# A change to a kernel

A Trainium2 kernel in raw Bass. Each change is traced through the code before it is run; then its result is given, and at the end why.

## The inputs

From the reference program:

~~~python
kernel_name = 'mk_metaformer_d1_conv_nhwc256_r4_3808c6'
~~~

The reference program's inputs, by name, type and shape:

~~~text
x: float32 [4, 32, 32, 64]
L0_conv_ln_g: float32 [64]
L0_conv_ln_b: float32 [64]
L0_conv_in_proj_w: float32 [256, 64]
L0_conv_conv_w: float32 [128, 4]
L0_conv_conv_b: float32 [128]
L0_conv_x_proj_w: float32 [36, 128]
L0_conv_dt_proj_w: float32 [128, 4]
L0_conv_dt_proj_b: float32 [128]
L0_conv_A_log: float32 [128, 16]
L0_conv_D: float32 [128]
L0_conv_out_proj_w: float32 [64, 128]
L0_conv_proj_w: float32 [64, 64]
L0_conv_proj_b: float32 [64]
L0_conv_skip_scale: float32 [1]
L0_ffn_gate_w: float32 [64, 8]
L0_ffn_gate_b: float32 [8]
L0_ffn_w1: float32 [8, 64, 256]
L0_ffn_b1: float32 [8, 256]
L0_ffn_w2: float32 [8, 256, 64]
L0_ffn_b2: float32 [8, 64]
~~~

## The kernel

This version passes the check below. Parts that the changes do not touch are left out, as marked.

~~~python
from contextlib import ExitStack
import concourse.bass as bass
from concourse import mybir
ALU = mybir.AluOpType
ACT = mybir.ActivationFunctionType
AX = mybir.AxisListType.X
F32 = mybir.dt.float32
BF16 = mybir.dt.bfloat16
I32 = mybir.dt.int32
P = 128
B, H, W, C = 4, 32, 32, 64
L = H * W
T = L // P
DI = 2 * C
N = 16
R = 4
TAPS = 4
HALF = 512
E, F = 8, 256
CAP = (B * L * 5 // 4 + E - 1) // E
ET = CAP // P
LN_C_EPS, LN_EPS = 1e-6, 1e-5
R_RES, R_PRB, R_ID, ROW = C, 2 * C, 2 * C + 1, 2 * C + 2
UNITS = [(b, 0, T) for b in range(B - 1)] + [(B - 1, 0, T // 2), (B - 1, T // 2, T // 2)]
# ... lines 25 to 31 stand in the diff
    def __init__(self, eng, sem, turn, steps):
        self.eng, self.sem, self.base, self.steps, self.n = eng, sem, turn * steps, steps, 0
    def __call__(self, ins):
        self.n += 1
        assert self.n <= self.steps
        ins.then_inc(self.sem, 1)
        self.eng.wait_ge(self.sem, self.base + self.n)
    def end(self):
        assert self.n == self.steps, (self.n, self.steps)
def metaformer_layer(nc, x, ln_g, ln_b, in_proj_w, conv_w, conv_b, x_proj_w, dt_proj_w, dt_proj_b, A_log,
                     D, out_proj_w, proj_w, proj_b, skip_scale, gate_w, gate_b, w1, b1, w2, b2, out):
    x_dram = x.rearrange("b h w c -> (b h w) c").rearrange("(b t p) c -> b p t c", b=B, p=P)
    out_rows = out.rearrange("b h w c -> (b h w) c")
    out_dram = out_rows.rearrange("(b t p) c -> b p t c", b=B, p=P)
    slots_dram = nc.dram_tensor("slots", (E * CAP, ROW), F32, kind="Internal").ap()
    bc_rows = nc.dram_tensor("bc_rows", (B, 2 * N, L), F32, kind="Internal").ap()
    with ExitStack() as ctx:
        def sb(name, shape, dt=F32):
            return ctx.enter_context(nc.sbuf_tensor(name, shape, dt))
        def sem(name):
            return ctx.enter_context(nc.semaphore(name))
        Bp = ctx.enter_context(nc.psum_tensor("Bp", [P, L], F32))
        Cp = ctx.enter_context(nc.psum_tensor("Cp", [P, L], F32))
        Yp = ctx.enter_context(nc.psum_tensor("Yp", [P, L], F32))
        M0 = ctx.enter_context(nc.psum_tensor("M0", [P, HALF], F32))
        M1 = ctx.enter_context(nc.psum_tensor("M1", [P, HALF], F32))
        ident = sb("ident", [P, P])
        tri = sb("tri", [P, P], BF16)
        ones = sb("ones", [P, P], BF16)
# ... lines 61 to 73 stand in the diff
        cb = sb("cb", [P, 1])
        xbc = sb("xbc", [2 * N, P])
        xdt = sb("xdt", [R, P])
        dtw = sb("dtw", [P, R])
# ... lines 78 to 85 left out
        gfold = sb("gfold", [C, C + 1])
        skcol = sb("skcol", [P, 1])
        cen = sb("cen", [C, C])
        sk = sb("sk", [C, C])
# ... lines 90 to 96 stand in the diff
        b1c = sb("b1c", [P, 2 * E])
        b2s = sb("b2s", [P, E, C])
        tapA = sb("tapA", [P, P])
        tapB = sb("tapB", [P, P])
# ... lines 101 to 106 left out
        PW = sb("PW", [C + 1, C])
        xs_in = sb("xs_in", [P, B, T, C])
# ... lines 109 to 111 left out
        du = sb("du", [P, 2, L])
        bcs = sb("bcs", [P, 2, L])
        fs = sb("fs", [P, 6, B * T])
        fz = sb("fz", [P, B, T, C])
        xnT = sb("xnT", [P, 3, L + 3])
        small = sb("small", [P, L], mybir.dt.uint8)
        tabs = sb("tabs", [P, L])
        trel = sb("trel", [P, L])
        te = sb("te", [P, L])
        dA = sb("dA", [P, 3, L])
        h = sb("h", [P, 3, L])
        prod = sb("prod", [P, 4, L])
        csb = sb("csb", [P, CSLOTS, L])
# ... lines 125 to 148 stand in the diff
            for d in dims:
                size *= d
            flat = buf[:, :, :].rearrange("p a l -> p (a l)")[:, start:start + size]
            names = "abcd"[:len(dims)]
# ... lines 153 to 158 left out
        squares = within(prod, 0, B * T, C)
        rows4 = within(h, 0, 4, ET, ROW)
        rows3 = within(csb, 0, 3, ET, ROW)
# ... lines 162 to 168 left out
        fin = within(dA, 2 * L, ET, C).bitcast(I32)
        x_first, x_rest = sem("x_first"), sem("x_rest")
        w_first, w_in, late_in = sem("w_first"), sem("w_in"), sem("late_in")
        pool_const, pool_init = sem("pool_const"), sem("pool_init")
        taps_done = sem("taps_done")
        bc_stored = sem("bc_stored")
        b_in = [sem(f"b_in{i}") for i in range(CSLOTS)]
        c_in = [sem(f"c_in{i}") for i in range(CSLOTS)]
        conv_tr, conv_ev, w_fold, w_tr, w_ev, w_mm, w_ready, aneg_done, a_exp = map(
            sem, "conv_tr conv_ev w_fold w_tr w_ev w_mm w_ready aneg_done a_exp".split())
        n_sum, n_mean, n_xm, n_sq, n_var, n_rstd, n_z = map(sem, "n_sum n_mean n_xm n_sq n_var n_rstd n_z".split())
        (f_tr, f_top, f_mx, f_xcr, f_mz, f_zr, f_silu, f_gate, f_bc, f_row, f_dt, f_am, f_abs, f_exp, f_one, f_ln, f_sq, f_less, f_high, f_pick, f_delta, f_du) = map(sem, (
             "f_tr f_top f_mx f_xcr f_mz f_zr f_silu f_gate f_bc f_row "
# ... lines 182 to 190 stand in the diff
        e_zero, e_tr, e_xT, e_up, e_h0, e_h1, e_dn, e_y, e_yo, e_dve, e_diff = map(sem, (
            "e_zero e_tr e_xT e_up e_h0 e_h1 e_dn e_y e_yo e_dve e_diff").split())
        def at(buf, b):
            return buf[:, b % 2, :]
        def at_half(buf, b, q):
            return buf[:, b % 2, q * HALF:(q + 1) * HALF]
        def at_tiles(buf, b):
            return buf[:, bass.ds(b, 1), :, :].rearrange("p b t c -> p (b t) c")
        def over(col, n):
            return col.unsqueeze(2).broadcast_to([P, col.shape[1], n])
        def first(b):
            return isinstance(b, int) and b == 0
        def last(v):
            return v == V - 1
        def span(v):
            return slice(UNITS[v][1] * P, (UNITS[v][1] + UNITS[v][2]) * P)
        def halves(v):
            return [q for q in range(2) if UNITS[v][1] <= 4 * q < UNITS[v][1] + UNITS[v][2]]
        def quads(v):
# ... lines 210 to 215 stand in the diff
        def bank(f, stage, q):
            if stage == "norm":
                return (M0, M1)[q][:, :]
            if stage == "rows":
                return (M1 if first(f) and q == 0 else M0)[:, :]
            if not first(f):
                return (M1 if (stage, q) == ("conv", 0) else M0)[:, :]
# ... lines 223 to 225 left out
        def _(sp):
            sp.dma_start(xs_in[:, 0], x_dram[0]).then_inc(x_first, 16)
            for dst, src in ((wi[:, :, :], in_proj_w.rearrange("(h p) c -> p h c", p=P)), (cw[:, :], conv_w),
                             (gcol[:, :], ln_g.unsqueeze(1)), (bcol[:, :], ln_b.unsqueeze(1)),
                             (cb[:, :], conv_b.unsqueeze(1))):
                sp.dma_start(dst, src).then_inc(w_first, 16)
            for dst, src in ((dtb[:, :], dt_proj_b.unsqueeze(1)),
# ... lines 233 to 238 left out
                sp.dma_start(dst, src).then_inc(w_in, 16)
            sp.dma_start(xs_in[:, 1:B], x_dram[1:B].rearrange("b p t c -> p b t c")).then_inc(x_rest, 16)
            for dst, src in ((w1s[0:C, :, :], w1.rearrange("e c f -> c e f")),
                             (w2s[:, :, :, :], w2.rearrange("e (h f) c -> f e h c", h=2)),
                             (b2s[:, :, :], b2.unsqueeze(0).broadcast_to([P, E, C]))):
                sp.dma_start(dst, src).then_inc(late_in, 16)
            def store_rows(s):
                sp.wait_ge(f_row, 2 * s + 2)
                sp.dma_start(bc_rows[s], bcs[0:2 * N, s % 2, :]).then_inc(bc_stored, 16)
            def bring_B(v, n):
                k, b, c = N * v + n, UNITS[v][0], span(v)
                if k >= CSLOTS:
                    sp.wait_ge(s_mul, k - CSLOTS + 1)
                sp.dma_start(bsb[:, k % CSLOTS, c], bc_rows[b, n:n + 1, c].broadcast_to([P, c.stop - c.start])
                             ).then_inc(b_in[k % CSLOTS], 16)
            def bring_C(v, n):
                k, b, c = N * v + n, UNITS[v][0], span(v)
                if k >= CSLOTS:
# ... lines 257 to 262 stand in the diff
                bring_B(v, 0)
                bring_B(v, 1)
                for n in range(N):
                    bring_C(v, n)
                    if n + 2 < N:
# ... lines 268 to 273 stand in the diff
                             ).then_inc(e_in[e], 16)
        @block.gpsimd
        def _(pool):
            po = nc.gpsimd
            po.memset(ident[:, :], 0.0).then_inc(pool_init, 1)
            po.memset(tri[:, :], 1.0).then_inc(pool_init, 1)
# ... lines 280 to 294 stand in the diff
            pool.wait_ge(pool_init, 3)
            pool.wait_ge(fill_done, 1)
            po.affine_select(out=ident[:, :], in_=ident[:, :], compare_op=ALU.not_equal, fill=1.0, base=0,
                             pattern=[[-1, P]], channel_multiplier=1)
            po.iota(fill[:, R_ID:R_ID + 1].bitcast(I32), pattern=[[0, 1]], base=NOWHERE,
# ... lines 300 to 306 stand in the diff
            pool.wait_ge(fill_done, 2)
            po.dma_start(slots_dram.rearrange("(k p) r -> p k r", p=P),
                         fill[:, :].unsqueeze(1).broadcast_to([P, E * ET, ROW])).then_inc(b_sent, 16)
            def input_norm(k, b0, b1):
# ... lines 311 to 313 left out
                po.tensor_tensor(fs[:, 1, c], fs[:, 0, c], invC[:, 0:m], ALU.mult).then_inc(n_mean, 1)
                pool.wait_ge(n_mean, k + 1)
                po.tensor_tensor(z, xin, over(fs[:, 1, c], C), ALU.subtract).then_inc(n_xm, 1)
                pool.wait_ge(n_var, k + 1)
                link = Chain(pool, n_rstd, k, 3)
                link(po.tensor_tensor(fs[:, 3, c], fs[:, 2, c], in_scale[:, 0:m], ALU.mult))
                link(po.tensor_tensor(fs[:, 4, c], fs[:, 3, c], in_eps[:, 0:m], ALU.add))
                link(po.tensor_tensor(fs[:, 5, c], fs[:, 4, c], mhalf[:, 0:m], ALU.pow))
                link.end()
                po.tensor_tensor(z, z, over(fs[:, 5, c], C), ALU.mult).then_inc(n_z, 1)
            def scan(v, n):
# ... lines 325 to 329 left out
                po.tensor_tensor(prod[:, k % 4, c], h[:, k % 3, c], csb[:, k % CSLOTS, c], ALU.mult).then_inc(s_pP, 1)
            def front(f, n):
                if n == 13:
                    pool.wait_ge(f_ln, f + 1)
                    po.tensor_tensor(tabs[:, :], yt_free[:, :], tabs[:, :], ALU.subtract).then_inc(f_less, 1)
# ... lines 335 to 378 stand in the diff
                for k in range(ET):
                    po.indirect_dma_start(out_rows, bass.IndirectOffsetOnAxis(
                        ap=xe[e][:, k, R_ID:R_ID + 1].bitcast(I32), axis=0), yo[:, e % 2, k, :], None,
                        bounds_check=B * L - 1, oob_is_err=False).then_inc(e_out[e % 2], 16)
# ... lines 383 to 385 left out
        def _(act):
            ac = nc.scalar
            def act_set():
                ac.preload_act_table_set("natural_log_exp_and_others")
            def front(f, n):
                if n == 0:
                    if first(f):
                        act.wait_ge(w_first, 16 * 5)
                    for q in range(2):
                        act.wait_ge(f_tr, 2 * f + q + 1)
                        ac.activation(xnT[0:C, f % 3, 3 + q * HALF:3 + (q + 1) * HALF], bank(f, "norm", q)[0:C], ACT.Identity,
                                      bias=bcol[:, :], scale=gcol[:, :])
                        ac.activation(xnT[C:P, f % 3, 2 + q * HALF:2 + (q + 1) * HALF], bank(f, "norm", q)[0:C],
                                      ACT.Identity, bias=bcol[:, :], scale=gcol[:, :]).then_inc(f_top, 1)
                if first(f):
                    if n in (3, 4):
                        q = n - 3
                        act.wait_ge(f_mx, q + 1)
                        ins = ac.activation(u[:, 0, HB[q]], bank(f, "conv", q), ACT.Silu, bias=cb[:, :])
                        if q == 1:
                            ins.then_inc(f_silu, 1)
                    if n in (5, 6):
                        q = n - 5
                        act.wait_ge(f_mz, q + 1)
                        ins = ac.activation(sz[:, 0, HB[q]], bank(f, "gate", q), ACT.Silu)
# ... lines 411 to 414 left out
                else:
# ... lines 416 to 427 left out
                    if n == 7:
                        act.drain()
                        ac.activation(at(u, f), at(u, f), ACT.Silu).then_inc(f_silu, 1)
                        ac.activation(at(sz, f), at(sz, f), ACT.Silu).then_inc(f_gate, 1)
                        act_set()
                for q in range(2):
                    if n == (BC_ALONE if first(f) else 8 + q):
# ... lines 435 to 437 left out
                        ac.activation(bcs[:, f % 2, HB[q]], bank(f, "rows", q), ACT.Copy).then_inc(f_row, 1)
                if first(f) and n in (10, 11):
                    act.wait_ge(f_dt, n - 9)
                    ac.activation(tabs[:, HB[n - 10]], bank(f, "step", n - 10), ACT.Abs,
                                  bias=dtb[:, :]).then_inc(f_abs, 1)
                if first(f) and n == 11:
                    act.drain()
                    ac.activation(at(du, f), tabs[:, :], ACT.Exp, scale=-1.0).then_inc(f_exp, 1)
# ... lines 446 to 452 stand in the diff
                    ac.activation(tabs[:, HB[q]], bank(f, "step", q), ACT.Abs, bias=dtb[:, :])
                    ac.activation(trel[:, HB[q]], bank(f, "step", q), ACT.Relu, bias=dtb[:, :]).then_inc(f_am, 1)
                if not first(f) and n == 11:
                    act.drain()
                    if f >= 2:
                        act.wait_ge(s_mul, 16 * (f - 1))
                    ac.activation(at(du, f), tabs[:, :], ACT.Exp, scale=-1.0)
                    act.drain()
                    ac.activation(yt_free[:, :], at(du, f), ACT.Copy, bias=1.0)
                if not first(f) and n == 12:
# ... lines 463 to 469 stand in the diff
                    act.wait_ge(s_scan, k - 2)
                ac.activation(dA[:, k % 3, c], delta[:, c], ACT.Exp, scale=aneg[:, n:n + 1]).then_inc(s_dA, 1)
            def carry(n):
                k = N * CARRY + n
                act.wait_ge(s_scan, k + 1)
                ac.activation(hl[:, n:n + 1], h[:, k % 3, HALF - 1:HALF], ACT.Copy).then_inc(s_hl, 1)
            def inverse_root(o, nt):
                ac.activation(bs[:, o + 1, 0:nt], bs[:, o, 0:nt], ACT.Ln, scale=1.0 / C, bias=eps5[:, 0:1])
                act.drain()
                return ac.activation(bs[:, o + 2, 0:nt], bs[:, o + 1, 0:nt], ACT.Exp, scale=-0.5)
            def back(v, n):
                nt = UNITS[v][2]
                if n == 2:
                    act.wait_ge(b_op, v + 1)
                    ac.activation(sq[:, 0:nt, :], tiles(M0[:, 0:nt * C], C, nt), ACT.Square).then_inc(b_sq, 1)
                    if not last(v):
                        ac.activation(y2[:, 0:nt, :], tiles(M0[:, 0:nt * C], C, nt), ACT.Copy).then_inc(b_y2, 1)
# ... lines 487 to 492 stand in the diff
                    ac.activation(bT[:, HB[q]], M1[0:C + 1, :], ACT.Copy).then_inc(b_n2T, 1)
                if n in (8, 9) and n - 8 < nt // 4:
                    q = n - 8
                    act.wait_ge(b_tr3, quads(v) + q + 1)
                    ac.activation(bT[0:C, HB[q]], M1[0:C, :], ACT.Copy).then_inc(b_h3T, 1)
# ... lines 498 to 512 stand in the diff
                ac.activation(squares[:, b0 * T:b1 * T, :], fz[:, b0:b1].rearrange("p b t c -> p (b t) c"),
                              ACT.Square).then_inc(n_sq, 1)
            input_norm(0, 0, 1)
            for n in range(8):
                front(0, n)
            act.wait_ge(w_in, 16 * 13)
            ac.activation(aneg[:, :], alog[:, :], ACT.Exp).then_inc(a_exp, 1)
            input_norm(1, 1, B)
# ... lines 521 to 523 left out
            for v in range(V):
                act.wait_ge(f_delta, UNITS[v][0] + 1)
# ... lines 526 to 548 left out
            for e in range(E):
# ... lines 550 to 554 left out
                ac.activation(h1[:, e % 2, :], Yp[:, 0:CAP], ACT.Relu,
                              bias=b1c[:, 2 * e + 1:2 * e + 2]).then_inc(e_h1, 1)
# ... lines 557 to 559 left out
        def _(pe):
            te_ = nc.tensor
            idn = ident[:, :]
# ... lines 563 to 582 left out
            def front(f, n):
                if n == 0:
# ... lines 585 to 590 left out
                    for q in range(2):
                        for t in range(4):
                            ins = te_.transpose(bank(f, "norm", q)[0:C, t * P:(t + 1) * P], fz[:, f, 4 * q + t, :],
# ... lines 594 to 622 left out
                if n in (9, 10):
# ... lines 624 to 626 left out
                    else:
                        if q == 0:
                            pe.wait_ge(f_row, 2 * f + 2)
                        else:
                            pe.wait_ge(f_am, 2 * f - 1)
                    te_.matmul(bank(f, "step", q), wdt[:, :], at_half(u, f, q), start=True, stop=True).then_inc(f_dt, 1)
            def add_state(v, n):
                k, b = N * v + n, UNITS[v][0]
                if n == 0:
                    pe.wait_ge(b_yg, v)
                    pe.wait_ge(f_silu, b + 1)
                    for q in halves(v):
                        te_.matmul(Yp[:, HB[q]], diagD[:, :], at_half(u, b, q), start=True, stop=False,
                                   skip_group_check=True)
                pe.wait_ge(s_pP, k + 1)
                for q in halves(v):
                    ins = te_.matmul(Yp[:, HB[q]], idn, prod[:, k % 4, HB[q]], start=False, stop=(n == 15),
                                     skip_group_check=True)
                ins.then_inc(s_sum, 1)
            def back(v, n):
# ... lines 647 to 652 stand in the diff
                                   stop=False, skip_group_check=True)
                    pe.wait_ge(b_yg, v + 1)
                    for t in range(nt):
                        tok = (t0 + t) * P
                        ins = te_.matmul(M0[:, t * C:(t + 1) * C], yt[:, tok:tok + P], woT[:, :], start=False,
                                         stop=(t == nt - 1), skip_group_check=True)
                    ins.then_inc(b_op, 1)
                if n in (4, 5) and n - 4 < nq:
                    q = n - 4
                    if q == 0:
                        pe.wait_ge(b_n2, v + 1)
                    else:
                        pe.wait_ge(b_n2T, quads(v) + 1)
                    for t in range(4):
                        ins = te_.transpose(M1[0:C + 1, t * P:(t + 1) * P], n2[:, 4 * q + t, :], idn)
                    ins.then_inc(b_tr, 1)
                if n == 6:
                    pe.wait_ge(b_n2T, quads(v + 1))
                    for t in range(nt):
                        ins = te_.matmul(M1[:, t * C:(t + 1) * C], bT[:, t * P:(t + 1) * P], PW[:, :], start=True, stop=True)
                    ins.then_inc(b_pr, 1)
                if n in (8, 9) and n - 8 < nq:
                    q = n - 8
                    if q == 0:
                        pe.wait_ge(b_t1, v + 1)
# ... lines 678 to 684 stand in the diff
                    pe.wait_ge(b_h3T, quads(v + 1))
# ... lines 686 to 700 stand in the diff
            pe.wait_ge(w_fold, 1)
            other_weights()
            weight_products()
            for n in (9, 10, 8):
                front(0, n)
            for v in range(V):
                for n in range(16):
                    if v + 1 < B:
# ... lines 709 to 722 left out
            def turn(e):
# ... lines 724 to 726 left out
                for k in range(ET):
                    ins = te_.transpose(Bp[0:C, k * P:(k + 1) * P], xe[e][:, k, 0:C], idn)
                ins.then_inc(e_tr, 1)
            def up(e):
                pe.wait_ge(e_xT, e + 1)
                for k, dst in enumerate((Cp, Yp)):
                    if e:
                        pe.wait_ge((e_h0, e_h1)[k], e)
                    for c in (slice(0, HALF), slice(HALF, CAP)):
                        ins = te_.matmul(dst[:, c], w1s[:, e, k * P:(k + 1) * P], xT[:, e % 2, c], start=True,
                                         stop=True)
                    ins.then_inc(e_up, 1)
            def down(e):
# ... lines 740 to 743 left out
                for k in range(ET):
                    for i, hid in enumerate((h0, h1)):
                        ins = te_.matmul((M0, M1)[e % 2][:, k * C:(k + 1) * C], hid[:, e % 2, k * P:(k + 1) * P],
# ... lines 747 to 764 left out
        def _(dve):
            ve = nc.vector
            X = mybir.AxisListType.X
            def input_sum(k, c):
                dve.wait_ge((x_first, x_rest)[k], 16)
                ve.reduce_sum(fs[:, 0, c], xs_in[:, :, :, :].rearrange("p b t c -> p (b t) c")[:, c, :],
                              X).then_inc(n_sum, 1)
            def input_squares(k, c):
                dve.wait_ge(n_sq, k + 1)
                ve.reduce_sum(fs[:, 2, c], squares[:, c, :], X).then_inc(n_var, 1)
            def front(f, n):
                if n == 14:
                    if first(f):
                        dve.wait_ge(f_ln, 1)
# ... lines 779 to 786 stand in the diff
                    dve.wait_ge(f_high, f + 1)
                    if not first(f):
                        dve.wait_ge(s_dA, 16 * f)
                    ve.tensor_tensor(delta[:, :], trel[:, :], tabs[:, :], ALU.subtract).then_inc(f_delta, 1)
                    dve.wait_ge(f_delta, f + 1)
                    ve.tensor_tensor(Cp[:, :], delta[:, :], at(u, f), ALU.mult).then_inc(f_du, 1)
            def drive(v, n):
# ... lines 794 to 797 left out
                ve.tensor_tensor(Bp[:, :], Cp[:, :], bsb[:, k % CSLOTS, :], ALU.mult).then_inc(s_mul, 1)
# ... lines 799 to 823 left out
            def back(v, n):
                b, t0, nt = UNITS[v]
                c = span(v)
                if n == 0:
                    dve.wait_ge(s_sum, 16 * v + 16)
                    dve.wait_ge(f_gate, b + 1)
                    ve.tensor_tensor(yt[:, c], Yp[:, c], sz[:, b % 2, c], ALU.mult).then_inc(b_yg, 1)
                if n == 2:
                    dve.wait_ge(b_sq, v + 1)
                    ve.reduce_sum(bs[:, 0, 0:nt], sq[:, 0:nt, :], X).then_inc(b_var, 1)
                if n == 3 and last(v):
                    dve.wait_ge(b_rs, v + 1)
                    ve.tensor_tensor(n2[:, 0:nt, 0:C], tiles(M0[:, 0:nt * C], C, nt), over(bs[:, 2, 0:nt], C),
# ... lines 837 to 898 stand in the diff
            dve.wait_ge(w_first, 16 * 5)
            for k in range(TAPS):
                ins = ve.tensor_scalar(taps[:, k, :], wi[:, 0, :], cw[:, k:k + 1], None, ALU.mult)
            ins.then_inc(taps_done, 1)
            input_squares(0, one)
            dve.wait_ge(conv_tr, 1)
            for dst, src in ((tapA[:, :], Cp[:, 0:128]), (tapB[:, :], Cp[:, 128:256]), (wzT[:, :], Cp[0:C, 256:384])):
                ins = ve.tensor_copy(dst, src)
            ins.then_inc(conv_ev, 1)
            dve.wait_ge(w_in, 16 * 13)
            dve.wait_ge(pool_const, 1)
            ve.tensor_scalar(gfold[:, 0:C], ident[0:C, 0:C], gcol[:, :], None, ALU.mult)
            ve.tensor_copy(gfold[:, C:C + 1], bcol[:, :])
            ve.tensor_scalar(diagD[:, :], ident[:, :], Dcol[:, :], None, ALU.mult)
            ve.tensor_scalar(cgw[:, 0:C], ident[0:C, 0:C], -1.0 / C, None, ALU.add)
            ve.tensor_scalar(cen[:, :], ident[0:C, 0:C], -1.0 / C, None, ALU.add).then_inc(w_fold, 1)
            dve.wait_ge(w_fold, 1)
            ve.tensor_scalar(sk[:, :], cen[:, :], skcol[0:C, :], None, ALU.mult)
            input_sum(1, rest_of_x)
            dve.wait_ge(w_tr, 1)
            for dst, src in ((bcT[:, :, :], Bp[:, 384:416].unsqueeze(1).broadcast_to([P, 4, 2 * N])), (dtwT[:, :], Bp[0:R, 512:640]),
                             (pwT[:, :], Bp[0:C, 704:768]), (b1c[:, :], Bp[:, 768:784])):
                ins = ve.tensor_copy(dst, src)
            ins.then_inc(w_ev, 1)
# ... lines 923 to 929 stand in the diff
            for q in range(2):
                dve.wait_ge(f_abs, q + 1)
                ve.tensor_scalar(trel[:, HB[q]], bank(0, "step", q), dtb[:, :], 0.0, ALU.add, ALU.max)
            input_squares(1, rest_of_x)
            dve.wait_ge(f_exp, 1)
            ve.tensor_scalar(h[:, 0, :], at(du, 0), 1.0, None, ALU.add).then_inc(f_one, 1)
            dve.wait_ge(f_one, 1)
            ve.tensor_scalar(h[:, 1, :], h[:, 0, :], -1.0, None, ALU.add)
            ve.tensor_tensor(trel[:, :], trel[:, :], at(du, 0), ALU.add).then_inc(f_high, 1)
# ... lines 939 to 941 left out
            for v in range(V):
                dve.wait_ge(f_du, UNITS[v][0] + 1)
# ... lines 944 to 957 left out
            for e in range(E):
                link = Chain(dve, e_dve, e, 4)
# ... lines 960 to 999 left out
~~~

## The check

Each version is built for the chip and then run in the instruction-level simulator with its race detector on. The run must end, and the outputs must be finite and agree with the reference within bounds. A version can fail by a data race, a semaphore race, a deadlock, NaN or inf, wrong values, a read of memory that it has not written, or a refusal by the build. The simulator fills memory that was never written with NaN and refuses most reads of bytes that still belong to an earlier tile.

## Change 1, to the kernel above

~~~diff
--- before.py
+++ after.py
@@ -25,7 +25,6 @@
 V = len(UNITS)
 CARRY = V - 2
 NOWHERE = 1 << 20
-CG_W = C + E
 BC_ALONE = 16
 CSLOTS = 4
 class Chain:
@@ -61,13 +60,12 @@
         revc = sb("revc", [P, T, E])
         revi = sb("revi", [P, T, E], I32)
         ids = sb("ids", [P, B, T], I32)
-        resets = sb("resets", [P, E, T + 1])
         mhalf = sb("mhalf", [P, B * T])
         invC = sb("invC", [P, B * T])
-        zero = sb("zero", [P, T], I32)
         in_scale = sb("in_scale", [P, B * T])
         in_eps = sb("in_eps", [P, B * T])
         eps5 = sb("eps5", [P, T])
+        edge = sb("edge", [P, 1])
         gcol = sb("gcol", [C, 1])
         bcol = sb("bcol", [C, 1])
         cw = sb("cw", [P, TAPS])
@@ -90,7 +88,8 @@
         diagD = sb("diagD", [P, P])
         gw = sb("gw", [C, E])
         gb = sb("gb", [P, E])
-        cgw = sb("cgw", [C, CG_W])
+        cgw = sb("cgw", [C, C])
+        ggw = sb("ggw", [C, E])
         w1s = sb("w1s", [P, E, F])
         w2s = sb("w2s", [P, E, 2, C])
         b1r = sb("b1r", [2 * E, P])
@@ -125,24 +124,19 @@
         bsb = sb("bsb", [P, CSLOTS, L])
         yt = sb("yt", [P, L])
         yt_free = yt
-        bs = sb("bs", [P, 28, T])
+        bs = sb("bs", [P, 25, T])
         y2 = sb("y2", [P, T, C])
         sq = sb("sq", [P, T, C])
-        cg = sb("cg", [P, T, CG_W])
+        cg = sb("cg", [P, T, C])
         hl = sb("hl", [P, N])
         n2 = sb("n2", [P, T, C + 1])
         bT = sb("bT", [C + 1, L])
-        rows = sb("rows", [P, T, ROW])
-        lgm = sb("lgm", [P, T, E])
-        lgb = sb("lgb", [P, T, E])
+        rows_ = sb("rows_", [P, 2, T, ROW])
         ld = sb("ld", [P, T, E])
         lex = sb("lex", [P, T, E])
-        lrev = sb("lrev", [P, T, E])
-        lpo = sb("lpo", [P, T, E])
-        oh = sb("oh", [P, E, T + 1], BF16)
-        before = sb("before", [P, E, T + 1], BF16)
-        chosen = sb("chosen", [P, T], I32)
-        slot = sb("slot", [P, T], I32)
+        oh = sb("oh", [P, E, T], BF16)
+        earlier = sb("earlier", [P, E, T], BF16)
+        slot = sb("slot", [P, 2, T], I32)
         fill = sb("fill", [P, ROW])
         def within(buf, start, *dims):
             size = 1
@@ -182,9 +176,10 @@
              "f_dt f_am f_abs f_exp f_one f_ln f_sq f_less f_high f_pick f_delta f_du").split())
         s_mul, s_dA, s_scan, s_pP, s_sum, s_hl = map(sem, "s_mul s_dA s_scan s_pP s_sum s_hl".split())
         (b_yg, b_op, b_sq, b_y2, b_var, b_rs, b_n2, b_tr, b_n2T, b_pr, b_t1, b_tr3, b_h3T, b_lg, b_cg, b_var3, b_rs3,
-         b_lgb, b_h3, b_ld, b_ex, b_oh, b_pos, b_idx, b_dve, b_dve2, b_dve3, b_res, b_sent) = map(sem, (
+         b_lgt, b_h3, b_ld, b_ex, b_oh, b_base, b_acc, b_pos, b_prb, b_ids, b_idx, b_dve, b_dve2, b_dve3, b_res,
+         b_sent) = map(sem, (
              "b_yg b_op b_sq b_y2 b_var b_rs b_n2 b_tr b_n2T b_pr b_t1 b_tr3 b_h3T b_lg b_cg b_var3 b_rs3 "
-             "b_lgb b_h3 b_ld b_ex b_oh b_pos b_idx b_dve b_dve2 b_dve3 b_res b_sent").split())
+             "b_lgt b_h3 b_ld b_ex b_oh b_base b_acc b_pos b_prb b_ids b_idx b_dve b_dve2 b_dve3 b_res b_sent").split())
         fill_done = sem("fill_done")
         e_in = [sem(f"e_in{e}") for e in range(E)]
         e_out = [sem(f"e_out{i}") for i in range(2)]
@@ -210,6 +205,12 @@
             return sum(UNITS[i][2] // 4 for i in range(v))
         def sent(v):
             return 16 + 16 * sum(UNITS[i][2] for i in range(v))
+        def rows(v):
+            return rows_[:, v % 2]
+        def work(i, nt):
+            return M0[:, i * T * E:i * T * E + nt * E].rearrange("p (t e) -> p t e", e=E)
+        def column(i, nt):
+            return M0[:, 6 * T * E + i * T:6 * T * E + i * T + nt]
         def tiles(psum, n, k=T):
             return psum.rearrange("p (t c) -> p t c", t=k)[:, :, 0:n]
         HB = [slice(0, HALF), slice(HALF, L)]
@@ -257,6 +258,10 @@
                     sp.wait_ge(s_pP, k - CSLOTS + 1)
                 sp.dma_start(csb[:, k % CSLOTS, c], bc_rows[b, N + n:N + n + 1, c].broadcast_to([P, c.stop - c.start])
                              ).then_inc(c_in[k % CSLOTS], 16)
+            def store_residual(v):
+                b, t0, nt = UNITS[v]
+                sp.wait_ge(b_t1, v + 1)
+                sp.dma_start(out_dram[b, :, t0:t0 + nt, :], rows(v)[:, 0:nt, R_RES:R_RES + C]).then_inc(b_res, 16)
             store_rows(0)
             for v in range(V):
                 sp.wait_ge(bc_stored, 16 * (UNITS[v][0] + 1))
@@ -268,6 +273,9 @@
                         bring_B(v, n + 2)
                     if n == 12 and v + 1 < B:
                         store_rows(v + 1)
+                    if n == 11 and v:
+                        store_residual(v - 1)
+            store_residual(V - 1)
             sp.wait_ge(b_sent, sent(V))
             for e in range(E):
                 sp.dma_start(xe[e], slots_dram[e * CAP:(e + 1) * CAP, :].rearrange("(k p) r -> p k r", p=P)
@@ -280,15 +288,14 @@
             po.memset(ones[:, :], 1.0)
             po.memset(mhalf[:, :], -0.5)
             po.memset(invC[:, :], 1.0 / C)
-            po.memset(zero[:, :], 0)
+            po.memset(edge[:, :], 255.0)
+            po.memset(earlier[:, :, :], 0.0)
             po.memset(in_scale[:, :], (1.0 + LN_EPS) / C)
             po.memset(in_eps[:, :], LN_C_EPS * LN_EPS)
             po.memset(eps5[:, :], LN_EPS)
-            po.memset(resets[:, :, :], 1.0)
             po.memset(last1[:, :], 0.0)
             po.memset(n2[:, :, C:C + 1], 1.0)
             po.memset(xnT[:, :, 0:3], 0.0)
-            po.memset(oh[:, :, 0:1], 0.0)
             po.memset(fill[:, :], 0.0).then_inc(fill_done, 1)
             po.iota(revi[:, :, :], pattern=[[0, T], [-1, E]], base=E, channel_multiplier=0)
             po.iota(ids[:, :, :], pattern=[[L, B], [P, T]], base=0, channel_multiplier=1).then_inc(pool_init, 1)
@@ -300,7 +307,6 @@
                     channel_multiplier=0).then_inc(fill_done, 1)
             po.affine_select(out=tri[:, :], in_=tri[:, :], compare_op=ALU.is_gt, fill=0.0, base=0,
                              pattern=[[1, P]], channel_multiplier=-1)
-            po.memset(resets[:, :, 0:1], 0.0)
             po.memset(last1[:, C:C + 1], 1.0)
             po.tensor_copy(revc[:, :, :], revi[:, :, :]).then_inc(pool_const, 1)
             pool.wait_ge(pool_const, 1)
@@ -335,44 +341,41 @@
                     po.tensor_tensor(trel[:, :], trel[:, :], at(du, f), ALU.add).then_inc(f_high, 1)
             def back(v, n):
                 b, t0, nt = UNITS[v]
-                if n == 4 and not last(v):
-                    pool.wait_ge(b_y2, v + 1)
-                    pool.wait_ge(b_rs, v + 1)
-                    po.tensor_tensor(n2[:, 0:nt, 0:C], y2[:, 0:nt, :], over(bs[:, 2, 0:nt], C), ALU.mult).then_inc(b_n2, 1)
-                if n == 13 and not last(v):
-                    pool.wait_ge(b_cg, quads(v + 1))
-                    pool.wait_ge(b_rs3, v + 1)
-                    po.tensor_tensor(lgm[:, 0:nt, :], cg[:, 0:nt, C:CG_W], over(bs[:, 12, 0:nt], E), ALU.mult)
-                    pool.drain()
-                    po.tensor_tensor(lgb[:, 0:nt, :], lgm[:, 0:nt, :], gb[:, :].unsqueeze(1).broadcast_to([P, nt, E]),
-                                     ALU.add).then_inc(b_lgb, 1)
-                if n == 14 and not last(v):
-                    po.tensor_copy(rows[:, 0:nt, R_ID:R_ID + 1].bitcast(I32), ids[:, b, t0:t0 + nt].unsqueeze(2))
-                    po.tensor_tensor(rows[:, 0:nt, 0:C], cg[:, 0:nt, 0:C], over(bs[:, 12, 0:nt], C),
-                                     ALU.mult).then_inc(b_h3, 1)
-                if n == 16:
-                    pool.wait_ge(b_idx, v + 1)
-                    po.tensor_tensor(slot[:, 0:nt], chosen[:, 0:nt], zero[:, 0:nt], ALU.add)
-                    pool.wait_ge(b_h3, v + 1)
-                    pool.drain()
-                    for t in range(nt):
-                        po.indirect_dma_start(slots_dram[:, :], bass.IndirectOffsetOnAxis(ap=slot[:, t:t + 1], axis=0),
-                                              rows[:, t, :], None, bounds_check=last_slot,
-                                              oob_is_err=False).then_inc(b_sent, 16)
-                    po.dma_start(out_dram[b, :, t0:t0 + nt, :], rows[:, 0:nt, R_RES:R_RES + C]).then_inc(b_res, 16)
+                if n == 13:
+                    if v:
+                        m = UNITS[v - 1][2]
+                        pool.wait_ge(b_pos, v)
+                        po.tensor_tensor(earlier[:, :, 0:m], earlier[:, :, 0:m], oh[:, :, 0:m], ALU.add).then_inc(b_acc, 1)
+                    if v >= 2:
+                        pool.wait_ge(b_sent, sent(v - 1))
+                    po.tensor_copy(rows(v)[:, 0:nt, R_ID:R_ID + 1].bitcast(I32),
+                                   ids[:, b, t0:t0 + nt].unsqueeze(2)).then_inc(b_ids, 1)
+            def scatter(v, t0, t1):
+                if t0 == 0:
+                    pool.wait_ge(b_sent, sent(v))
+                pool.wait_ge(b_idx, v + 1)
+                pool.wait_ge(b_h3, v + 1)
+                pool.wait_ge(b_prb, v + 1)
+                for t in range(t0, t1):
+                    po.indirect_dma_start(slots_dram[:, :], bass.IndirectOffsetOnAxis(ap=slot[:, v % 2, t:t + 1], axis=0),
+                                          rows(v)[:, t, :], None, bounds_check=last_slot,
+                                          oob_is_err=False).then_inc(b_sent, 16)
             last_slot = po.to_reg(E * CAP - 1)
             input_norm(0, 0, 1)
             input_norm(1, 1, B)
             for v in range(V):
                 for n in range(16):
+                    if v >= 2 and n < UNITS[v - 2][2] // 2:
+                        scatter(v - 2, 2 * n, 2 * n + 2)
                     if v:
                         back(v - 1, n)
                     if v + 1 < B:
                         front(v + 1, n)
                     scan(v, n)
-                if v:
-                    back(v - 1, 16)
-            back(V - 1, 16)
+            scatter(V - 2, 0, UNITS[V - 2][2])
+            for n in range(16):
+                back(V - 1, n)
+            scatter(V - 1, 0, UNITS[V - 1][2])
             pool.wait_ge(b_res, 16 * V)
             for e in range(E):
                 pool.wait_ge(e_yo, e + 1)
@@ -446,7 +449,9 @@
                 if first(f) and n == 12:
                     act.wait_ge(f_one, 1)
                     ac.activation(tabs[:, :], h[:, 0, :], ACT.Ln).then_inc(f_ln, 1)
-                    ac.activation(te[:, :], at(du, f), ACT.Square, scale=0.5 ** 0.5).then_inc(f_sq, 1)
+                    ac.activation(te[:, :], at(du, f), ACT.Square, scale=0.5 ** 0.5)
+                    ac.activation(small[:, :], at(du, f), ACT.Relu, scale=-255.0 * 1024.0,
+                                  bias=edge[:, :]).then_inc(f_sq, 1)
                 if not first(f) and n in (10, 11):
                     q = n - 10
                     act.wait_ge(f_dt, 2 * f + q + 1)
@@ -463,7 +468,9 @@
                     act.drain()
                     ac.activation(tabs[:, :], yt_free[:, :], ACT.Ln)
                     ac.activation(yt_free[:, :], yt_free[:, :], ACT.Copy, bias=-1.0).then_inc(f_ln, 1)
-                    ac.activation(te[:, :], at(du, f), ACT.Square, scale=0.5 ** 0.5).then_inc(f_sq, 1)
+                    ac.activation(te[:, :], at(du, f), ACT.Square, scale=0.5 ** 0.5)
+                    ac.activation(small[:, :], at(du, f), ACT.Relu, scale=-255.0 * 1024.0,
+                                  bias=edge[:, :]).then_inc(f_sq, 1)
             def decay(v, n):
                 k, c = N * v + n, span(v)
                 if k >= 3:
@@ -487,6 +494,11 @@
                 if n == 3:
                     act.wait_ge(b_var, v + 1)
                     inverse_root(0, nt).then_inc(b_rs, 1)
+                    if not last(v):
+                        act.drain()
+                        for t in range(nt):
+                            ins = ac.activation(n2[:, t, 0:C], y2[:, t, :], ACT.Copy, scale=bs[:, 2, t:t + 1])
+                        ins.then_inc(b_n2, 1)
                 if n in (5, 6) and n - 5 < nt // 4:
                     q = n - 5
                     act.wait_ge(b_tr, quads(v) + q + 1)
@@ -498,15 +510,25 @@
                 if n in (10, 11) and n - 10 < nt // 4:
                     q = n - 10
                     act.wait_ge(b_lg, quads(v) + q + 1)
-                    src = tiles(M1[:, 0:4 * CG_W], CG_W, 4)
-                    ac.activation(sq[:, 4 * q:4 * q + 4, :], src[:, :, 0:C], ACT.Square)
+                    src = tiles(M1[:, 0:4 * C], C, 4)
+                    ac.activation(sq[:, 4 * q:4 * q + 4, :], src, ACT.Square)
                     ac.activation(cg[:, 4 * q:4 * q + 4, :], src, ACT.Copy).then_inc(b_cg, 1)
                 if n == 13:
                     act.wait_ge(b_var3, v + 1)
                     inverse_root(10, nt).then_inc(b_rs3, 1)
+                    if not last(v):
+                        act.drain()
+                        if v >= 2:
+                            act.wait_ge(b_sent, sent(v - 1))
+                        for t in range(nt):
+                            ins = ac.activation(rows(v)[:, t, 0:C], cg[:, t, :], ACT.Copy, scale=bs[:, 12, t:t + 1])
+                        ins.then_inc(b_h3, 1)
                 if n == 15:
                     act.wait_ge(b_ld, v + 1)
                     ac.activation(lex[:, 0:nt, :], ld[:, 0:nt, :], ACT.Exp).then_inc(b_ex, 1)
+                    act.wait_ge(b_oh, v + 1)
+                    ac.activation(bs[:, 23, 0:nt], bs[:, 21, 0:nt], ACT.Copy, scale=-float(CAP),
+                                  bias=float(E * CAP)).then_inc(b_base, 1)
             ac.preload_act_table(ACT.Silu)
             def input_norm(k, b0, b1):
                 act.wait_ge(n_xm, k + 1)
@@ -647,6 +669,8 @@
                 b, t0, nt = UNITS[v]
                 nq = nt // 4
                 if n == 1:
+                    if v:
+                        pe.wait_ge(b_idx, v)
                     for t in range(nt):
                         tok = 3 + (t0 + t) * P
                         te_.matmul(M0[:, t * C:(t + 1) * C], xnT[0:C, b % 3, tok:tok + P], sk[:, :], start=(t == 0),
@@ -678,7 +702,7 @@
                     else:
                         pe.wait_ge(b_h3T, quads(v) + 1)
                     for t in range(4):
-                        ins = te_.transpose(M1[0:C, t * P:(t + 1) * P], rows[:, 4 * q + t, R_RES:R_RES + C], idn)
+                        ins = te_.transpose(M1[0:C, t * P:(t + 1) * P], rows(v)[:, 4 * q + t, R_RES:R_RES + C], idn)
                     ins.then_inc(b_tr3, 1)
                 if n in (10, 11) and n - 10 < nq:
                     q = n - 10
@@ -686,15 +710,31 @@
                     if q == 1:
                         pe.wait_ge(b_cg, quads(v) + 1)
                     for t in range(4):
-                        ins = te_.matmul(M1[:, t * CG_W:(t + 1) * CG_W], bT[0:C, (4 * q + t) * P:(4 * q + t + 1) * P],
+                        ins = te_.matmul(M1[:, t * C:(t + 1) * C], bT[0:C, (4 * q + t) * P:(4 * q + t + 1) * P],
                                          cgw[:, :], start=True, stop=True)
                     ins.then_inc(b_lg, 1)
+                if n == 12:
+                    if v + 2 < B:
+                        pe.wait_ge(f_am, 2 * (v + 2))
+                    for t in range(nt):
+                        ins = te_.matmul(M0[:, t * E:(t + 1) * E], bT[0:C, t * P:(t + 1) * P], ggw[:, :], start=True,
+                                         stop=True)
+                    ins.then_inc(b_lgt, 1)
                 if n == 15:
                     pe.wait_ge(b_oh, v + 1)
-                    te_.matmul(M1[:, T * E:2 * T * E], tri[:, :], oh[:, :, 1:T + 1], start=True, stop=False,
-                               skip_group_check=True)
-                    te_.matmul(M1[:, T * E:2 * T * E], ones[:, :], before[:, :, 0:T], start=False, stop=True,
-                               skip_group_check=True).then_inc(b_pos, 1)
+                    rank = M1[:, T * E:2 * T * E].rearrange("p (e t) -> p e t", e=E)
+                    te_.matmul(rank[:, :, 0:nt], tri[:, :], oh[:, :, 0:nt], start=True, stop=False, skip_group_check=True)
+                    for t in range(nt - 1):
+                        ins = te_.matmul(rank[:, :, t + 1:nt], ones[:, :],
+                                         oh[:, :, t:t + 1].broadcast_to([P, E, nt - 1 - t]), start=False,
+                                         stop=(v == 0 and t == nt - 2), skip_group_check=True)
+                    if v:
+                        pe.wait_ge(b_acc, v)
+                        for t in range(T):
+                            ins = te_.matmul(rank[:, :, 0:nt], ones[:, :],
+                                             earlier[:, :, t:t + 1].broadcast_to([P, E, nt]), start=False,
+                                             stop=(t == T - 1), skip_group_check=True)
+                    ins.then_inc(b_pos, 1)
             conv_weights()
             for n in range(7):
                 front(0, n)
@@ -779,8 +819,6 @@
                         ve.tensor_tensor(tabs[:, :], h[:, 1, :], tabs[:, :], ALU.subtract).then_inc(f_less, 1)
                     dve.wait_ge(f_less, f + 1)
                     dve.wait_ge(f_sq, f + 1)
-                    ve.tensor_scalar(small[:, :], at(du, f), 2.0 ** -10, None, ALU.is_lt)
-                    dve.drain()
                     ve.copy_predicated(tabs[:, :], small[:, :], te[:, :]).then_inc(f_pick, 1)
                 if n == 15:
                     dve.wait_ge(f_pick, f + 1)
@@ -837,62 +875,51 @@
                                      ALU.mult).then_inc(b_n2, 1)
                 if n == 7:
                     dve.wait_ge(b_pr, v + 1)
-                    dve.wait_ge(b_sent, sent(v))
-                    if v:
-                        dve.wait_ge(b_res, 16 * v)
-                    ve.tensor_tensor(rows[:, 0:nt, R_RES:R_RES + C], tiles(M1[:, 0:nt * C], C, nt),
+                    if v >= 2:
+                        dve.wait_ge(b_sent, sent(v - 1))
+                        dve.wait_ge(b_res, 16 * (v - 1))
+                    ve.tensor_tensor(rows(v)[:, 0:nt, R_RES:R_RES + C], tiles(M1[:, 0:nt * C], C, nt),
                                      xs_in[:, b, t0:t0 + nt, :], ALU.add).then_inc(b_t1, 1)
                 if n == 12:
                     dve.wait_ge(b_cg, quads(v + 1))
                     ve.reduce_sum(bs[:, 10, 0:nt], sq[:, 0:nt, :], X).then_inc(b_var3, 1)
-                if n == 13 and v == CARRY:
-                    ve.memset(oh[:, :, nt + 1:T + 1], 0.0)
+                if n == 13:
+                    link = Chain(dve, b_dve, v, 3)
+                    dve.wait_ge(b_lgt, v + 1)
+                    dve.wait_ge(b_rs3, v + 1)
+                    link(ve.tensor_tensor(work(1, nt), work(0, nt), over(bs[:, 12, 0:nt], E), ALU.mult))
+                    link(ve.tensor_tensor(work(2, nt), work(1, nt), gb[:, :].unsqueeze(1).broadcast_to([P, nt, E]), ALU.add))
+                    link(ve.tensor_reduce(bs[:, 20, 0:nt], work(2, nt), X, ALU.max))
+                    link.end()
+                    ve.tensor_tensor(work(3, nt), work(2, nt), over(bs[:, 20, 0:nt], E), ALU.is_equal)
+                    ve.tensor_tensor(ld[:, 0:nt, :], work(2, nt), over(bs[:, 20, 0:nt], E), ALU.subtract).then_inc(b_ld, 1)
                 if n == 14:
+                    link = Chain(dve, b_dve2, v, 2)
+                    dve.wait_ge(b_ld, v + 1)
+                    link(ve.tensor_tensor(work(4, nt), work(3, nt), revc[:, 0:nt, :], ALU.mult))
+                    link(ve.tensor_reduce(bs[:, 21, 0:nt], work(4, nt), X, ALU.max))
+                    link.end()
+                    if v:
+                        dve.wait_ge(b_acc, v)
+                    ve.tensor_tensor(oh[:, :, 0:nt].rearrange("p e t -> p t e"), work(4, nt),
+                                     over(bs[:, 21, 0:nt], E), ALU.is_equal).then_inc(b_oh, 1)
                     if last(v):
-                        dve.wait_ge(b_rs3, v + 1)
-                        ve.tensor_tensor(lgm[:, 0:nt, :], cg[:, 0:nt, C:CG_W], over(bs[:, 12, 0:nt], E), ALU.mult)
-                        dve.drain()
-                        ve.tensor_tensor(lgb[:, 0:nt, :], lgm[:, 0:nt, :], gb[:, :].unsqueeze(1).broadcast_to([P, nt, E]),
-                                         ALU.add).then_inc(b_lgb, 1)
-                    link = Chain(dve, b_dve, v, 3)
-                    dve.wait_ge(b_lgb, v + 1)
-                    link(ve.tensor_reduce(bs[:, 20, 0:nt], lgb[:, 0:nt, :], X, ALU.max))
-                    ve.tensor_tensor(ld[:, 0:nt, :], lgb[:, 0:nt, :], over(bs[:, 20, 0:nt], E), ALU.subtract).then_inc(b_ld, 1)
-                    dve.wait_ge(b_ld, v + 1)
-                    link(ve.scalar_tensor_tensor(lrev[:, 0:nt, :], ld[:, 0:nt, :], 0.0, revc[:, 0:nt, :], ALU.is_equal,
-                                                 ALU.mult))
-                    link(ve.tensor_reduce(bs[:, 21, 0:nt], lrev[:, 0:nt, :], X, ALU.max))
-                    link.end()
-                    link = Chain(dve, b_dve2, v, 2)
-                    link(ve.tensor_tensor(oh[:, :, 1:nt + 1].rearrange("p e t -> p t e"), lrev[:, 0:nt, :],
-                                          over(bs[:, 21, 0:nt], E), ALU.is_equal))
-                    ve.tensor_tensor_scan(before[:, :, :].rearrange("p e t -> p (e t)"),
-                                          resets[:, :, :].rearrange("p e t -> p (e t)"),
-                                          oh[:, :, :].rearrange("p e t -> p (e t)"), 0.0, ALU.mult,
-                                          ALU.add).then_inc(b_oh, 1)
-                    dve.wait_ge(b_oh, v + 1)
-                    link(ve.tensor_copy(oh[:, :, 0:1], before[:, :, T:T + 1]))
-                    link.end()
-                    if last(v):
-                        ve.tensor_tensor(rows[:, 0:nt, 0:C], cg[:, 0:nt, 0:C], over(bs[:, 12, 0:nt], C),
+                        ve.tensor_tensor(rows(v)[:, 0:nt, 0:C], cg[:, 0:nt, :], over(bs[:, 12, 0:nt], C),
                                          ALU.mult).then_inc(b_h3, 1)
                 if n == 15:
+                    link = Chain(dve, b_dve3, v, 5)
                     dve.wait_ge(b_ex, v + 1)
-                    link = Chain(dve, b_dve3, v, 7)
                     link(ve.reduce_sum(bs[:, 22, 0:nt], lex[:, 0:nt, :], X))
-                    link(ve.reciprocal(rows[:, 0:nt, R_PRB:R_PRB + 1], bs[:, 22, 0:nt].unsqueeze(2)))
-                    if last(v):
-                        ve.tensor_copy(rows[:, 0:nt, R_ID:R_ID + 1].bitcast(I32), ids[:, b, t0:t0 + nt].unsqueeze(2))
-                    link(ve.tensor_scalar(bs[:, 23, 0:nt], bs[:, 21, 0:nt], -float(CAP), float(E * CAP), ALU.mult, ALU.add))
+                    ve.reciprocal(rows(v)[:, 0:nt, R_PRB:R_PRB + 1], bs[:, 22, 0:nt].unsqueeze(2)).then_inc(b_prb, 1)
                     dve.wait_ge(b_pos, v + 1)
-                    link(ve.tensor_tensor(lpo[:, 0:nt, :], M1[:, T * E:2 * T * E].rearrange("p (e t) -> p t e", e=E)[:, 0:nt],
-                                          oh[:, :, 1:nt + 1].rearrange("p e t -> p t e"), ALU.mult))
-                    link(ve.reduce_sum(bs[:, 24, 0:nt], lpo[:, 0:nt, :], X))
-                    link(ve.tensor_scalar(bs[:, 25, 0:nt], bs[:, 24, 0:nt], float(CAP), float(2 * E * CAP), ALU.is_ge,
-                                          ALU.mult))
-                    link(ve.tensor_tensor(bs[:, 26, 0:nt], bs[:, 24, 0:nt], bs[:, 23, 0:nt], ALU.add))
+                    link(ve.tensor_tensor(work(5, nt), M1[:, T * E:2 * T * E].rearrange("p (e t) -> p t e", e=E)[:, 0:nt],
+                                          oh[:, :, 0:nt].rearrange("p e t -> p t e"), ALU.mult))
+                    link(ve.reduce_sum(column(0, nt), work(5, nt), X))
+                    link(ve.tensor_scalar(bs[:, 24, 0:nt], column(0, nt), float(CAP), float(2 * E * CAP), ALU.is_ge, ALU.mult))
+                    dve.wait_ge(b_base, v + 1)
+                    link(ve.tensor_tensor(column(1, nt), column(0, nt), bs[:, 23, 0:nt], ALU.add))
                     link.end()
-                    ve.tensor_tensor(chosen[:, 0:nt], bs[:, 26, 0:nt], bs[:, 25, 0:nt], ALU.add).then_inc(b_idx, 1)
+                    ve.tensor_tensor(slot[:, v % 2, 0:nt], column(1, nt), bs[:, 24, 0:nt], ALU.add).then_inc(b_idx, 1)
             one, rest_of_x = slice(0, T), slice(T, B * T)
             ve.memset(w1s[C:P, :, :], 0.0)
             input_sum(0, one)
@@ -923,7 +950,7 @@
             dve.wait_ge(w_mm, 1)
             ve.tensor_copy(wdt[:, :], Bp[:, 0:P])
             ve.tensor_copy(woT[:, :], Bp[:, 640:704])
-            ve.tensor_copy(cgw[:, C:CG_W], Bp[0:C, 848:848 + E])
+            ve.tensor_copy(ggw[:, :], Bp[0:C, 848:848 + E])
             ve.tensor_copy(PW[:, :], Bp[0:C + 1, 784:784 + C]).then_inc(w_ready, 1)
             dve.wait_ge(a_exp, 1)
             ve.tensor_scalar(aneg[:, :], aneg[:, :], -1.0, None, ALU.mult).then_inc(aneg_done, 1)
~~~

### Trace

1. Hunks in order.
- `CG_W`, `resets`, `zero` go; `edge`, `ggw` arrive; `cgw`, `cg` shrink to C columns; `bs` has 25 rows.
- `rows_` gets two slots by `v % 2`; `oh` and `earlier` are [P,E,T] bf16; `slot` is double.
- Semaphores `b_lgt`, `b_base`, `b_acc`, `b_prb`, `b_ids` are new; `b_lgb` goes.
- `work` and `column` are views of M0.
- SP stores residuals. Pool loses most of `back`, its `drain`, and its residual DMA; it gains the `earlier` add and `scatter`.
- ACT writes `small`, `n2`, `rows`, `bs[:, 23]`.
- PE puts gate logits in M0 at n==12 and sums ranks in M1.
- DVE routes through M0.

2. Sizes. `work(5)` spans columns 320 to 383, and `column(1)` ends at 400, inside 512. The highest `bs` row used is 24 of 25. SBUF shrinks in `resets`, `lgm`, `lgb`, `lrev`, `lpo`; `rows_` adds 8*130*4 = 4160 bytes. Growth is small, so no sum is needed.

3. Operand legality on DVE. `work(1)` takes M0 and SBUF `bs`; `work(2)` takes M0 and `gb`; `work(4)` takes M0 and `revc`; `work(5)` takes M1 and SBUF `oh`; `column(1)` takes M0 and `bs`. Each has one PSUM tensor input, within the Trainium skill's PSUM limit, and every PSUM write is fp32. Pool touches no PSUM. All legal.

4. Chain counts. n==13 makes 3 links for 3 steps, n==14 makes 2 for 2, and n==15 makes reduce, `work(5)`, `column(0)`, `tensor_scalar`, `column(1)` = 5 for 5. The asserts hold.

5. Does the M0 reuse collide with the front? Units are 0..4, with T=8 tiles for 0..2 and 4 for 3 and 4. `back(0)` runs in unit 1 beside `front(2)`. At n==12 PE waits `f_am` for 2*2 = 4, and each non-first front gives two increments, so both step reads by ACT are over. For v=2 and later no front remains. Earlier readers of M0 (ACT Square, ACT Copy, DVE n2) come before `b_n2`, which PE awaited at n==4. The next back's M0 matmul is behind `pe.wait_ge(b_idx, v)`. `front(3, 0)` in unit 2 transposes into M0 and M1 behind waits at lines 585 to 590, which are left out. M1 already had a DVE reader at n==15, but the wait itself cannot be seen.

6. Ranks. `start=True` on `rank[:, :, 0:nt]` covers every column added to later. For nt=8, t runs 0..6 adding tile t to columns t+1..7; then for v>0 all eight columns of `earlier` are added. For v=0 the stop falls at t=6. `earlier` begins at zero by memset. Pool adds `oh` of unit v-1 after `b_pos` reaches v, so PE has finished reading both; DVE overwrites `oh` only after `b_acc` reaches v, and its own read of `oh` was linked. For v=4, m=4, right for unit 3. Counts stay small integers, exact in bf16. The sums are right.

7. Cycles? DVE n==14 of v=4 needs `b_acc` 4, which Pool gives in `back(4, 13)` after `scatter(3)`, needing `b_idx` 4 from unit 3's back. That comes earlier, so no cycle. SP at n==11 of unit v waits `b_t1` v from DVE n==7; `bring_C` has reached n=11 by then. DVE n==7 at v=2 waits `sent(1)` = 144 and `b_res` 16; scatter(0) runs in unit 2 and back(2) in unit 3. Nothing circular.

8. `small`: Relu(255 - 261120x) reaches 0 at x = 2^-10, so the mask means x < 2^-10, bar values rounding to zero next to the edge, where the series and the logarithm nearly agree. `edge` is memset before Pool work that ACT later awaits through `n_xm`. Values hold.

9. `rows(v)` slots. Writers for v>=2 wait `sent(v-1)`: unit v-2's scatters are done. The residual write waits `b_res` 16*(v-1). ACT's h3 columns and Pool's id column wait the same `sent(v-1)`. WAR is closed.

10. Who orders the row's contents before the scatter reads them? The indirect DMA reads `rows(v)[:, t, :]`, all 130 columns. h3: `pool.wait_ge(b_h3, v + 1)`. Probability: `b_prb`. Residual: `b_t1`, which leads through PE and ACT to `b_h3`. Offsets: `b_idx`. The id column R_ID is written by Pool: `po.tensor_copy(rows(v)[:, 0:nt, R_ID:R_ID + 1].bitcast(I32), ...).then_inc(b_ids, 1)`. The name is new, so any wait on it must be in the diff, and no `wait_ge(b_ids, ...)` stands there. The old `pool.drain()` in front of the scatters is gone.

11. Does some other chain carry it? For v=0 the copy in unit 1 at n=13 comes before `front(2, 13)`'s `f_less` on Pool; DVE awaits `f_less` at n==14 and gives `b_idx` later, so Pool's wait on `b_idx` could cover the copy. The same goes for v=1. For v=2 no front runs in unit 3, so only `s_pP` from later scans could carry it. For v=4 the case is bare: `for n in range(16): back(V - 1, n)` issues the copy, with no Pool compute after it, then `scatter(V - 1, 0, 4)` waits `b_sent`, `b_idx`, `b_h3`, `b_prb`. `b_acc` is incremented by the instruction before the copy. None of these is caused by the copy.

12. Is Pool's program order enough? The Trainium skill's GPSIMD page says completion gates whatever waits on the instruction's semaphore and does not hold back the next Pool instruction; the descriptors come from a pair of Q7 cores, and the data is read by SDMA engines. So nothing there makes the DMA wait until the copy lands. The kernel's own `pool.wait_ge(fill_done, 2)` before the DMA of `fill` shows the needed form. Nothing orders this write and this read.

13. Remaining: `bs[:, 23]` is behind `b_base`; `ggw` is written before `w_ready`; `lex` follows `b_ex`. These close.

14. Weighing: the one open fault is the id column of `rows(v)`, written by a Pool compute and read by a DMA with no wait on `b_ids`, surest at v=4. It holds on every schedule as a missing edge, though timing might hide its values. The forecast is a data race report; the remaining doubt is whether the detector counts Pool's own order, and the unseen wait of step 5.

Verdict before the run: it fails with a data race (chance of passing: 27 in 100).

### Result

The version failed with a data race.

~~~text
RaceCondition: Single-core race (core 0)
READ(rows_) without proper synchronization with prior op WRITE(rows_) which is Pool instruction #162, but this READ is only synchronized with Pool instructions through #161. The current op is SDMA packets on SWDGE queue 0 (qPoolDynamic) engines 0,1,2,3,4,5,6,7,8,9,10,11,12,13,14,15 (#29 on engine 0).
Prior Instruction I-886 :  PL TensorCopy wait:S[b_sent]>=400 out=[dt.int32@rows__set+129:[[2080, 128], [130, 4]]] in=[dt.int32@ids_set+28:[[32, 128], [1, 4]]]  update:S[b_ids]++1
Current Instruction I-891 :  PL DMACopy wait:S[b_prb]>=5 out=[dt.float32@slots_set:[[130, 5120], [1, 130]]] in=[dt.float32@rows__set:[[2080, 128], [1, 130]], dt.int32@slot_set:[[16, 128], [1, 1]], R[Pool_val_5119_449]] queue=qPoolDynamic mode=Copy oob_is_err=False cce_op=AluOpType.bypass single_packet=False ant_dge_precooked=False  update:S[b_sent]+=16
~~~

## Trying a fix

Step 10 found this fault, and step 11 its barest case: I-886 is the id copy of v=4 (`ids` offset 28, column 129 of `rows_`, Pool #162), and I-891 is the scatter behind `b_prb>=5`, synchronized with Pool only through #161. `scatter` lacks a wait on `b_ids`.

~~~diff
--- before.py
+++ after.py
@@ -357,4 +357,5 @@
                 pool.wait_ge(b_h3, v + 1)
                 pool.wait_ge(b_prb, v + 1)
+                pool.wait_ge(b_ids, v + 1)
                 for t in range(t0, t1):
                     po.indirect_dma_start(slots_dram[:, :], bass.IndirectOffsetOnAxis(ap=slot[:, v % 2, t:t + 1], axis=0),
~~~

Every unit's copy raises `b_ids` once, so `v + 1` counts exactly the copies up to unit v, and Pool issues each `back(v, 13)` before `scatter(v)`: no cycle arises. The wait covers all five units' scatters. The message stops at the last unit, so earlier waits were already run; the expert phase behind it remains unseen, and a hidden fault or wrong values there are the remaining doubt. Chance of passing: 88 in 100.

The patched version passed the check.

The pass confirms that the missing wait was the reported fault and that nothing behind it, the expert phase included, fails this check; the patched version was not run on a chip. The patch cures the fault: Pool awaits the id copy, whose count is `v + 1`, in front of each unit's row reads. No part of the change is given up.

## Why change 1 failed

The rule that decides the case is the checker's: Pool's own program order does not hold the scatter back; the Trainium skill's GPSIMD page says beside it that an instruction's completion gates what waits on its semaphore and does not hold back the next Pool instruction.

In the passing kernel, `b_h3` and `pool.drain()` stood between the id copy and the scatters in units before the last; in the last unit DVE copied the ids ahead of `b_idx`.

On a chip the `b_idx` chain probably outlasts a copy of four elements per partition, so actual damage is unclear (not run).

The trace in hindsight. Steps 10 to 12 decided it, and they hold.

The doubt in step 14, whether the checker counts Pool's own program order towards a DMA, is settled: it does not. Step 5 rested partly on the left-out PE waits of `front`; the pass of the patched version shows no conflict reported there. The trace named no second fault, and the run showed none.

To carry over. Before a DMA that reads what a compute instruction wrote, look for a drain of the writing engine, where that engine also issues the DMA, or a wait that the write leads to, on its own semaphore or through a chain of other waits; issuing both from one engine is not enough. Check the last unit too, where there may be no later instruction of the same engine to carry the order.
